# Tail of the first phase reordered on the tensor engine: last relation tiles, first scale spread, filler matmuls and the vector engine's x_lo order

A Trainium2 kernel in raw Bass, reviewed for correctness before it was run.

## The reference

~~~python
import numpy as np
import jax
import jax.numpy as jnp
def _softmax(x, axis=-1):
    return jax.nn.softmax(x, axis=axis)
def _gelu(x):
    return jax.nn.gelu(x, approximate=True)
def _silu(x):
    return jax.nn.silu(x)
def _sigmoid(x):
    return jax.nn.sigmoid(x)
def _layernorm(x, axis=-1, eps=1e-05):
    m = jnp.mean(x, axis=axis, keepdims=True)
    v = jnp.var(x, axis=axis, keepdims=True)
    return (x - m) / jnp.sqrt(v + eps)
def _scatter_add(tgt, idx, src, axis=0):
    return tgt.at[idx].add(src)
def _segment_sum(src, seg, n):
    return jax.ops.segment_sum(src, seg, n)
kernel_name = 'mk_adaln_ffn_d1_seqx_r2_1dd338'
def setup_inputs(seed: int=0):
    np.random.seed(seed)
    _w = jnp.asarray
    def _rec_inputs():
        import jax
        import jax.numpy as jnp
        _rk = jax.random.key(seed)
        x = 0.000341 + 1 * jax.random.normal(jax.random.fold_in(_rk, 1), (4, 1024, 512), jnp.float32)
        _lenS = 1024 - jax.random.randint(jax.random.fold_in(_rk, 7), (4,), 0, max(1, 1024 // 4) + 1, jnp.int32)
        _lenS2 = 1024 - jax.random.randint(jax.random.fold_in(_rk, 8), (4,), 0, max(1, 1024 // 4) + 1, jnp.int32)
        cond_512 = -0.003599 + 1.01223 * jax.random.normal(jax.random.fold_in(_rk, 11), (4, 256), jnp.float32)
        return (x, cond_512)
    x, cond_512 = _rec_inputs()
    def _L0_cond_setup():
        import jax, jax.numpy as jnp
        import numpy as np
        B, L, D = (8, 1024, 512)
        key = jax.random.key(seed)
        k0, k1, k2, k3 = jax.random.split(key, 4)
        hidden0 = jax.random.normal(k0, (B, D // 2), dtype=jnp.float32)
        hidden1 = jax.random.normal(k1, (B, D // 2), dtype=jnp.float32)
        x = jax.random.normal(k2, (B, L, D), dtype=jnp.float32)
        W = jax.random.normal(k3, (3 * D, D), dtype=jnp.float32) * (1.0 / np.sqrt(3 * D))
        b = jnp.zeros((D,), dtype=jnp.float32)
        return {'hidden0': hidden0, 'hidden1': hidden1, 'x': x, 'W': W, 'b': b}
    _L0_cond_all = _L0_cond_setup()
    _L0_cond_in = {k: v for k, v in _L0_cond_all.items() if k in ('W', 'b')}
    del _L0_cond_all
    def _L0_ffn_setup():
        import jax, jax.numpy as jnp
        import numpy as np
        EPS = 1e-08
        def _ste(x, q):
            return x + jax.lax.stop_gradient(q - x)
        def quant_act_uint8(x):
            s = jax.lax.stop_gradient(jnp.maximum(jnp.max(x), EPS)) / 255.0
            q = jnp.clip(jnp.round(x / s), 0.0, 255.0) * s
            return (_ste(x, q), s)
        def quant_weight_int8_perchannel(w):
            s = jax.lax.stop_gradient(jnp.maximum(jnp.max(jnp.abs(w), axis=1, keepdims=True), EPS)) / 127.0
            q = jnp.clip(jnp.round(w / s), -128.0, 127.0) * s
            return (_ste(w, q), s[:, 0])
        def quant_bias_int32(b, s_in, s_w):
            s = jax.lax.stop_gradient(s_in * s_w)
            q = jnp.round(b / s) * s
            return _ste(b, q)
        def quant_linear(x, w, b):
            xq, s_in = quant_act_uint8(x)
            wq, s_w = quant_weight_int8_perchannel(w)
            bq = quant_bias_int32(b, s_in, s_w)
            return jnp.einsum('btd,fd->btf', xq, wq) + bq
        key = jax.random.key(seed)
        k1, k2, k3, k4, k5 = jax.random.split(key, 5)
        B, S, D, F = (4, 1024, 512, 2048)
        return {'x': jax.random.normal(k1, (B, S, D), dtype=jnp.float32), 'w1': jax.random.normal(k2, (F, D), dtype=jnp.float32) * (1.0 / np.sqrt(D)), 'b1': jax.random.normal(k3, (F,), dtype=jnp.float32) * 0.01, 'w2': jax.random.normal(k4, (D, F), dtype=jnp.float32) * (1.0 / np.sqrt(F)), 'b2': jax.random.normal(k5, (D,), dtype=jnp.float32) * 0.01}
    _L0_ffn_all = _L0_ffn_setup()
    _L0_ffn_in = {k: v for k, v in _L0_ffn_all.items() if k in ('w1', 'b1', 'w2', 'b2')}
    del _L0_ffn_all
    return {'x': x, 'cond_512': cond_512, 'L0_cond_W': _L0_cond_in['W'], 'L0_cond_b': _L0_cond_in['b'], 'L0_ffn_w1': _L0_ffn_in['w1'], 'L0_ffn_b1': _L0_ffn_in['b1'], 'L0_ffn_w2': _L0_ffn_in['w2'], 'L0_ffn_b2': _L0_ffn_in['b2']}
def reference(x, cond_512, L0_cond_W, L0_cond_b, L0_ffn_w1, L0_ffn_b1, L0_ffn_w2, L0_ffn_b2):
    import jax
    import jax.numpy as jnp
    def _L0_cond_ref(hidden0, hidden1, x, W, b):
        import jax, jax.numpy as jnp
        import numpy as np
        B, L, D = (8, 1024, 512)
        hidden = jnp.concatenate([hidden0, hidden1], axis=-1)
        x_mean = jnp.mean(x, axis=1, keepdims=True)
        ones_L = jnp.ones((1, L, 1), dtype=x.dtype)
        fused = jnp.concatenate([x, x_mean * ones_L, hidden[:, None, :] * ones_L], axis=-1)
        relation = jax.nn.relu(jnp.einsum('bld,do->blo', fused, W) + b)
        return relation
    def _L0_ffn_ref(x, w1, b1, w2, b2):
        import jax, jax.numpy as jnp
        import numpy as np
        EPS = 1e-08
        def _ste(x, q):
            return x + jax.lax.stop_gradient(q - x)
        def quant_act_uint8(x):
            s = jax.lax.stop_gradient(jnp.maximum(jnp.max(x), EPS)) / 255.0
            q = jnp.clip(jnp.round(x / s), 0.0, 255.0) * s
            return (_ste(x, q), s)
        def quant_weight_int8_perchannel(w):
            s = jax.lax.stop_gradient(jnp.maximum(jnp.max(jnp.abs(w), axis=1, keepdims=True), EPS)) / 127.0
            q = jnp.clip(jnp.round(w / s), -128.0, 127.0) * s
            return (_ste(w, q), s[:, 0])
        def quant_bias_int32(b, s_in, s_w):
            s = jax.lax.stop_gradient(s_in * s_w)
            q = jnp.round(b / s) * s
            return _ste(b, q)
        def quant_linear(x, w, b):
            xq, s_in = quant_act_uint8(x)
            wq, s_w = quant_weight_int8_perchannel(w)
            bq = quant_bias_int32(b, s_in, s_w)
            return jnp.einsum('btd,fd->btf', xq, wq) + bq
        h = jax.nn.relu(quant_linear(x, w1, b1))
        return quant_linear(h, w2, b2)
    x = x + _L0_ffn_ref(_L0_cond_ref(cond_512, cond_512, x, L0_cond_W, L0_cond_b), L0_ffn_w1, L0_ffn_b1, L0_ffn_w2, L0_ffn_b2)
    return x
_drawn_inputs = setup_inputs
def setup_inputs(seed=0):
    import zlib
    import numpy as np
    out = dict(_drawn_inputs(seed))
    spreads = {'L0_cond_b': (0.0, 0.1)}
    factors = {'L0_ffn_b1': 8.0, 'L0_ffn_b2': 6.253}
    for name, (base, spread) in spreads.items():
        noise = np.random.default_rng([zlib.crc32(name.encode()), seed]).standard_normal(out[name].shape)
        drawn = base * np.exp(spread * noise) if base else spread * noise
        out[name] = jnp.asarray(drawn.astype(out[name].dtype))
    for name, factor in factors.items():
        out[name] = (out[name] * factor).astype(out[name].dtype)
    return out
~~~

## The kernel before

This version passed the check below.

~~~python
from contextlib import ExitStack
import concourse.bass as bass
from concourse import mybir
ALU = mybir.AluOpType
ACT = mybir.ActivationFunctionType
AX = mybir.AxisListType
F32 = mybir.dt.float32
F32R = mybir.dt.float32r
BF16 = mybir.dt.bfloat16
I32 = mybir.dt.int32
I16 = mybir.dt.int16
I8 = mybir.dt.int8
U8 = mybir.dt.uint8
P = 128
TB = 512
EPS = 1e-8
LOWEST = -3.0e38
INT_EDGE = 2.0 ** 31
BANKS = 8
def adaln_quantized_ffn(nc, x, cond, cond_w, cond_b, w1, b1, w2, b2, out):
    B, S, D = x.shape
    C = cond.shape[1]
    F = w1.shape[0]
    T = B * S
    NB = T // TB
    KD = D // P
    FT = F // P
    TJ = TB // P
    KC = 2 * KD
    CK = C // P
    Q = P // 4
    SLOTS = NB // 2
    FQ = FT // 4
    WC = 4 * D
    HB = FT * TB
    assert S == 2 * TB and D == TB and F == WC and NB == 2 * B == 2 * KD and NB % 4 == 0
    x_blocks = x.rearrange("b s d -> (b s) d").rearrange("(n p j) d -> n p (j d)", p=P, j=TJ)
    out_blocks = out.rearrange("b s d -> (b s) d").rearrange("(n p j) d -> n p (j d)", p=P, j=TJ)
    cw_rows = cond_w.rearrange("(k p) o -> p k o", p=P)
    w1_chunks = w1.rearrange("(c j p) d -> c p j d", p=P, j=4)
    w2_chunks = w2.rearrange("(c p) f -> c p f", p=P)
    spill = nc.dram_tensor("hidden_spill", [SLOTS, P, HB], F32, kind="Internal").ap()
    with ExitStack() as ctx:
        def sb(name, shape, dt=F32, stack=ctx):
            return stack.enter_context(nc.sbuf_tensor(name, shape, dt))
        def sem(name):
            return ctx.enter_context(nc.semaphore(name))
        ident = sb("ident", [P, P])
        ident_bf = sb("ident_bf", [P, P], BF16)
        ones_row = sb("ones_row", [1, P])
        fold = sb("fold", [P, B])
        condb_col = sb("condb_col", [P, KD])
        b1_col = sb("b1_col", [P, FT])
        xsum = sb("xsum", [P, NB * KD])
        raw_max = sb("raw_max", [P, NB * KD])
        bias1 = sb("bias1", [P, KD, B])
        bias1_inv = sb("bias1_inv", [P, KD, B])
        top1 = sb("top1", [P, B, KD])
        col = sb("col", [P, 1])
        peak = sb("peak", [1, 1])
        s_in = sb("s_in", [P, 1])
        s_in_inv = sb("s_in_inv", [P, 1])
        wmax = sb("wmax", [P, 2, 4])
        winv = sb("winv", [P, 2, 4])
        sw1 = sb("sw1", [P, FT])
        sw2 = sb("sw2", [P, KD])
        s1 = sb("s1", [P, FT])
        s1_inv = sb("s1_inv", [P, FT])
        qb1 = sb("qb1", [P, FT])
        qb1_t = sb("qb1_t", [P, FT])
        qb1_i = sb("qb1_i", [P, FT], I32)
        hmax = sb("hmax", [P, FT])
        htop = sb("htop", [P, FT])
        s_h = sb("s_h", [P, 1])
        s_h_inv = sb("s_h_inv", [P, 1])
        s_quant = sb("s_quant", [P, FT])
        s2_b = sb("s2_b", [P, D])
        b2_b = sb("b2_b", [P, D])
        steps = sb("steps", [P, 2, 4, TB], I16)
        w1_t = sb("w1_t", [P, KD, F], BF16)
        w2_t = sb("w2_t", [P, FT, D], BF16)
        pool_r = sb("pool_r", [P, NB * 1024])
        pool_q = sb("pool_q", [P, 2 * WC])
        with ExitStack() as first:
            x_in = sb("x_in", [P, 2, TJ, D], F32, first)
            x_hi = sb("x_hi", [P, 2, KD, TB], F32R, first)
            x_lo = sb("x_lo", [P, 2, KD, TB], F32R, first)
            cw_hi = sb("cw_hi", [P, KD, D], F32R, first)
            cw_lo = sb("cw_lo", [P, KD, D], F32R, first)
        hidden = sb("hidden", [P, SLOTS * HB])
        raw = hidden[:, 2 * HB:4 * HB]
        cw_in = pool_r[:, 0:KD * D].rearrange("p (k o) -> p k o", k=KD)
        cw_rest = pool_r[:, KD * D:3 * KD * D].rearrange("p (k o) -> p k o", k=KC)
        w_steps = pool_r[:, 3 * KD * D:3 * KD * D + WC // 4].bitcast(I8)
        w_bf = pool_r[:, 3 * KD * D + WC // 4:3 * KD * D + WC // 4 + WC // 2].bitcast(BF16)
        rows = pool_r[:, 15 * WC // 4:4 * WC]
        cond_rows = rows[0:B, 0:C].rearrange("b (k p) -> b k p", k=CK)
        condb_rows = rows[0:KD, C:C + P]
        b1_rows = rows[0:FT, C + P:C + 2 * P]
        bias_in = rows[:, 0:(KD + CK) * Q].rearrange("p (k q) -> p k q", q=Q)
        act_q = pool_r[:, :].bitcast(BF16)
        x_res = pool_r
        w_in = pool_q[:, :].rearrange("p (b c) -> p b c", b=2)
        hid_q = [w1_t[:, :, :].rearrange("p k f -> p (k f)").rearrange("p (f t) -> p f t", t=TB),
                 pool_q[:, :].bitcast(BF16).rearrange("p (f t) -> p f t", t=TB)]
        bias_parts = steps[:, 0, 0:2, :].bitcast(F32).rearrange("p a b -> p (a b)")
        b2_tmp = steps[:, 1, 0:2, :].bitcast(F32).rearrange("p a b -> p (a b)")
        steps_u8 = steps[:, :, :, :].bitcast(U8).rearrange("p a b t -> p (a b t)")
        bank = [ctx.enter_context(nc.psum_tensor(f"bank{i}", [P, 512], F32)) for i in range(BANKS)]
        XT = bank[0:4]
        REL = bank[4:6]
        WT = [bank[6][:, :].bitcast(BF16), bank[7][:, :].bitcast(BF16)]
        x0_landed = sem("x0_landed")
        x_landed = [sem("x_landed0"), sem("x_landed1")]
        cw_landed = [sem(f"cw_landed{k}") for k in range(KD)]
        rest_landed = sem("rest_landed")
        rows_landed = sem("rows_landed")
        b2_landed = sem("b2_landed")
        w_landed = [sem("w_landed0"), sem("w_landed1")]
        zeroed = sem("zeroed")
        ident_ready = sem("ident_ready")
        dve_step = sem("dve_step")
        cols_turned = sem("cols_turned")
        cw_hi_ready = sem("cw_hi_ready")
        cw_lo_ready = sem("cw_lo_ready")
        x_turned = sem("x_turned")
        hi_ready = sem("hi_ready")
        lo_ready = sem("lo_ready")
        rel_done = sem("rel_done")
        rel_taken = sem("rel_taken")
        winv_ready = sem("winv_ready")
        sw_ready = sem("sw_ready")
        w_steps_ready = sem("w_steps_ready")
        w_bf_ready = sem("w_bf_ready")
        w_turned = sem("w_turned")
        w_taken = sem("w_taken")
        mean_ready = sem("mean_ready")
        bias_done = sem("bias_done")
        parts_ready = sem("parts_ready")
        top_ready = sem("top_ready")
        top_turned = sem("top_turned")
        peak_ready = sem("peak_ready")
        peak_spread = sem("peak_spread")
        s_in_ready = sem("s_in_ready")
        act_steps_ready = sem("act_steps_ready")
        first_act_ready = sem("first_act_ready")
        act_q_ready = sem("act_q_ready")
        sw2_spread = sem("sw2_spread")
        sw2_copied = sem("sw2_copied")
        h_done = sem("h_done")
        h_taken = sem("h_taken")
        spilled = [sem("spilled0"), sem("spilled1")]
        reloaded = [sem("reloaded0"), sem("reloaded1")]
        xres_landed = [sem("xres_landed0"), sem("xres_landed1")]
        s_quant_ready = sem("s_quant_ready")
        steps_ready = sem("steps_ready")
        first_hid_ready = sem("first_hid_ready")
        hid_ready = sem("hid_ready")
        y_done = sem("y_done")
        y_taken = sem("y_taken")
        sums_ready = sem("sums_ready")
        stored = [sem("stored0"), sem("stored1")]
        last_pieces = [(j, bank[TJ + j], slice(0, D)) for j in range(TJ - 1)]
        last_pieces += [(TJ - 1, bank[BANKS - 1], slice(0, D // 2)), (TJ - 1, bank[0], slice(D // 2, D))]
        block = ctx.enter_context(nc.Block())
        @block.sync
        def _(sp):
            def load_x(n, par):
                sp.dma_start(x_in[:, par, :, :].rearrange("p j d -> p (j d)"),
                             x_blocks[bass.ds(n, 1), :, :].rearrange("a p c -> (a p) c")
                             ).then_inc(x_landed[par], 16)
            def load_w(chunks, n, par):
                dst = w_in[:, par, :]
                src = chunks[bass.ds(n, 1)]
                if chunks is w1_chunks:
                    dst = dst.rearrange("p (j d) -> p j d", j=4)
                    src = src.rearrange("a p j d -> (a p) j d")
                else:
                    src = src.rearrange("a p f -> (a p) f")
                sp.dma_start(dst, src).then_inc(w_landed[par], 16)
            def load_half(h, landed):
                half = slice(h * TJ // 2, (h + 1) * TJ // 2)
                sp.dma_start(x_in[:, 0, half, :].rearrange("p j d -> p (j d)"),
                             x_blocks[0, :, half.start * D:half.stop * D]).then_inc(landed, 16)
            def load_cw(chunks):
                for k in chunks:
                    sp.dma_start(cw_in[:, k, :], cw_rows[:, k, :]).then_inc(cw_landed[k], 16)
            load_half(0, x0_landed)
            load_cw(range(KD // 2))
            load_half(1, x_landed[0])
            sp.dma_start(cond_rows, cond.rearrange("b (k p) -> b k p", p=P)).then_inc(rows_landed, 16)
            sp.dma_start(condb_rows, cond_b.rearrange("(k p) -> k p", p=P)).then_inc(rows_landed, 16)
            sp.dma_start(b1_rows, b1.rearrange("(k p) -> k p", p=P)).then_inc(rows_landed, 16)
            load_cw(range(KD // 2, KD))
            load_x(1, 1)
            load_w(w1_chunks, 0, 0)
            load_w(w1_chunks, 1, 1)
            sp.dma_start(cw_rest, cw_rows[:, KD:3 * KD, :]).then_inc(rest_landed, 16)
            sp.dma_start(b2_b[:, :], b2.partition_broadcast(P)).then_inc(b2_landed, 16)
            for par in range(2):
                sp.sem_inc(spilled[par], 16)
                sp.sem_inc(reloaded[par], 16)
            for n in range(2):
                sp.wait_ge(x_turned, KD * (n + 1))
                load_x(n + 2, n)
                sp.wait_ge(w_steps_ready, 4 * (n + 1))
                load_w(w1_chunks, n + 2, n)
            with sp.Fori(1, 3) as it:
                for par in range(2):
                    n = 2 * it + par
                    sp.wait_ge(x_turned, KD * (n + 1))
                    load_x(n + 2, par)
                    sp.wait_ge(w_steps_ready, 4 * (n + 1))
                    load_w(w2_chunks, n - 2, par)
            with sp.Fori(0, SLOTS // 2) as it:
                for par in range(2):
                    n = 2 * it + par
                    sp.wait_ge(spilled[par], 16 + 16 * FQ * it)
                    for q in range(FQ):
                        sp.wait_ge(h_taken, BANKS + FT * n + 4 * (q + 1))
                        sp.dma_start(
                            spill[bass.ds(n, 1), :, q * 4 * TB:(q + 1) * 4 * TB].rearrange("a p c -> (a p) c"),
                            hidden[:, bass.ds(n * HB + q * 4 * TB, 4 * TB)]).then_inc(spilled[par], 16)
            for i in range(SLOTS):
                sp.wait_ge(h_done, FT * (2 * i + 2))
                sp.wait_ge(xres_landed[i % 2], 16 * (i // 2))
                sp.dma_start(x_res[:, i * WC:(i + 1) * WC], x_blocks[i + SLOTS]).then_inc(xres_landed[i % 2], 16)
            for par in range(2):
                sp.wait_ge(spilled[par], 16 + 16 * FQ * SLOTS // 2)
            def reload(n, it, par):
                sp.wait_ge(reloaded[par], 16 + 16 * FQ * it)
                for q in range(FQ):
                    sp.wait_ge(hid_ready, 2 + FQ * n + q + 1)
                    sp.dma_start(
                        hidden[:, bass.ds(n * HB + q * 4 * TB, 4 * TB)],
                        spill[bass.ds(n, 1), :, q * 4 * TB:(q + 1) * 4 * TB].rearrange("a p c -> (a p) c")
                    ).then_inc(reloaded[par], 16)
            def store(n, slot, blk, par):
                sp.wait_ge(y_taken, 2 + n + 1)
                sp.dma_start(out_blocks[bass.ds(blk, 1), :, :].rearrange("a p c -> (a p) c"),
                             x_res[:, bass.ds(slot * WC, WC)]).then_inc(stored[par], 16)
            with sp.Fori(0, SLOTS // 2) as it:
                for par in range(2):
                    reload(2 * it + par, it, par)
                for par in range(2):
                    n = 2 * it + par
                    store(n, n, n + SLOTS, par)
                    sp.wait_ge(stored[par], 16 * (it + 1))
                    sp.wait_ge(xres_landed[par], 16 * (SLOTS // 2 + it))
                    sp.dma_start(x_res[:, bass.ds(n * WC, WC)],
                                 x_blocks[bass.ds(n, 1), :, :].rearrange("a p c -> (a p) c")
                                 ).then_inc(xres_landed[par], 16)
            for n in range(SLOTS - 1):
                store(n + SLOTS, n, n, n % 2)
            n = SLOTS - 1
            for i, (j, _, cols) in enumerate(last_pieces):
                sp.wait_ge(y_taken, 2 + NB - 1 + i + 1)
                sp.dma_start(out_blocks[n, :, j * D + cols.start:j * D + cols.stop],
                             x_res[:, n * WC + j * D + cols.start:n * WC + j * D + cols.stop]
                             ).then_inc(stored[1], 16)
            sp.wait_ge(stored[0], 16 * SLOTS)
            sp.wait_ge(stored[1], 16 * (SLOTS - 1 + len(last_pieces)))
        @block.gpsimd
        def _(pool):
            pool.memset(ident[:, :], 0.0).then_inc(zeroed, 1)
            pool.memset(ident_bf[:, :], 0.0).then_inc(zeroed, 1)
            pool.wait_ge(zeroed, 2)
            for m in (ident, ident_bf):
                pool.affine_select(out=m[:, :], in_=m[:, :], compare_op=ALU.not_equal, fill=1.0, base=0,
                                   pattern=[[-1, P]], channel_multiplier=1).then_inc(ident_ready, 1)
        @block.tensor
        def _(pe):
            pe.sem_inc(w_turned, 1)
            pe.wait_ge(ident_ready, 2)
            def keep_warm(products, moving, free_bank=bank[2]):
                for _ in range(products):
                    pe.matmul(free_bank[:, 0:moving.shape[-1]], ident_bf[:, :], moving, start=True, stop=True)
            def turn_x(n, it, par):
                pe.wait_ge(x_landed[par], 16 * (it + 1))
                for k in range(KD):
                    pe.wait_ge(lo_ready, KD * (n - 1) + k + 1)
                    for j in range(TJ):
                        mm = pe.transpose(XT[k][:, j * P:(j + 1) * P], x_in[:, par, j, k * P:(k + 1) * P],
                                          ident[:, :])
                    mm.then_inc(x_turned, 1)
            def relation(n, par, ot):
                pe.wait_ge(rel_taken, KD * n + ot + 1)
                for k in range(KD):
                    if ot == 0:
                        pe.wait_ge(lo_ready, KD * n + k + 1)
                        pe.wait_ge(cw_lo_ready, k + 1)
                    for m, (w, v) in enumerate(((cw_hi, x_hi), (cw_hi, x_lo), (cw_lo, x_hi))):
                        mm = pe.matmul(REL[ot % 2][:, :], w[:, k, ot * P:(ot + 1) * P], v[:, par, k, :],
                                       start=(k == 0 and m == 0), stop=(k == KD - 1 and m == 2))
                mm.then_inc(rel_done, 1)
            def turn_w(n, half):
                if half == 0:
                    pe.wait_ge(w_bf_ready, 1 + n + 1)
                pe.wait_ge(w_taken, 1 + 2 * n + half)
                for t in range(8):
                    c = (8 * half + t) * P
                    mm = pe.transpose(WT[half][:, t * P:(t + 1) * P], w_bf[:, c:c + P], ident_bf[:, :])
                mm.then_inc(w_turned, 1)
            for h, landed in enumerate((x0_landed, x_landed[0])):
                keep_warm((40, 16)[h], ident_bf[:, :], REL[0])
                pe.wait_ge(landed, 16)
                for k in range(KD):
                    for j in range(h * TJ // 2, (h + 1) * TJ // 2):
                        mm = pe.transpose(XT[k][:, j * P:(j + 1) * P], x_in[:, 0, j, k * P:(k + 1) * P],
                                          ident[:, :])
                    if h == 1:
                        mm.then_inc(x_turned, 1)
            pe.wait_ge(rows_landed, 48)
            turned = bank[7]
            for k in range(CK):
                pe.transpose(turned[:, k * B:(k + 1) * B], cond_rows[:, k, :], ident[0:B, 0:B])
            pe.transpose(turned[:, 64:64 + KD], condb_rows, ident[0:KD, 0:KD])
            pe.transpose(turned[:, 128:128 + FT], b1_rows, ident[0:FT, 0:FT]).then_inc(cols_turned, 1)
            with pe.Fori(0, NB // 2 - 1) as it:
                for par in range(2):
                    n = 2 * it + par
                    relation(n, par, 0)
                    turn_x(n + 1, it + par, 1 - par)
                    for ot in range(1, KD):
                        relation(n, par, ot)
                    for half in range(2):
                        turn_w(n, half)
            n = NB - 2
            relation(n, 0, 0)
            turn_x(n + 1, NB // 2 - 1, 1)
            for ot in range(1, KD):
                relation(n, 0, ot)
            for half in range(2):
                turn_w(n, half)
            pe.wait_ge(mean_ready, 2)
            pe.wait_ge(lo_ready, KD * (NB - 1) + 1)
            pe.wait_ge(rest_landed, 16)
            for k in range(KC):
                v = bias_in[:, k if k < KD else KD + (k - KD) % CK, :]
                mm = pe.matmul(XT[0][(k % 4) * Q:(k % 4 + 1) * Q, :], v, cw_rest[:, k, :],
                               start=(k < 4), stop=(k >= KC - 4))
            mm.then_inc(bias_done, 1)
            n = NB - 1
            for ot in range(2):
                relation(n, 1, ot)
            pe.wait_ge(lo_ready, KD * NB)
            pe.wait_ge(parts_ready, 1)
            for k in range(KD):
                mm = pe.matmul(XT[3][:, k * B:(k + 1) * B], bias_parts[:, k * P:(k + 1) * P], fold[:, :],
                               start=True, stop=True)
            mm.then_inc(bias_done, 1)
            relation(n, 1, 2)
            for half in range(2):
                turn_w(n, half)
            pe.wait_ge(sw_ready, NB)
            for k in range(KD):
                mm = pe.matmul(XT[2][:, k * P:(k + 1) * P], sw2[:, k:k + 1].to_broadcast([P, P]),
                               ident[:, :], start=True, stop=True)
            mm.then_inc(sw2_spread, 1)
            relation(n, 1, KD - 1)
            def spread_peak(count):
                keep_warm(6, w2_t[:, 0, :])
                pe.wait_ge(top_ready, count)
                pe.transpose(XT[0][0:1, 0:P], col[:, :], ident[:, :]).then_inc(top_turned, 1)
                keep_warm(2, w2_t[:, 0, :])
                pe.wait_ge(peak_ready, count)
                pe.matmul(XT[1][:, 0:1], ones_row[:, :], peak[:, :], start=True, stop=True
                          ).then_inc(peak_spread, 1)
                keep_warm(8, w2_t[:, 0, :])
            pe.wait_ge(sw2_copied, 1)
            pe.wait_ge(w_taken, 2 + 2 * NB)
            spread_peak(1)
            pe.wait_ge(sw2_copied, 1)
            def product1(n, ft):
                pe.wait_ge(h_taken, FT * n + ft + 1)
                for k in range(KD):
                    mm = pe.matmul(bank[ft % BANKS][:, :], w1_t[:, k, ft * P:(ft + 1) * P],
                                   act_q[:, bass.ds(n * (KD * TB) + k * TB, TB)],
                                   start=(k == 0), stop=(k == KD - 1))
                mm.then_inc(h_done, 1)
            pe.wait_ge(h_taken, BANKS)
            for k in range(KD):
                pe.wait_ge(first_act_ready, k + 1)
                for ft in range(BANKS):
                    mm = pe.matmul(bank[ft][:, :], w1_t[:, k, ft * P:(ft + 1) * P], act_q[:, k * TB:(k + 1) * TB],
                                   start=(k == 0), stop=(k == KD - 1))
                    if k == KD - 1:
                        mm.then_inc(h_done, 1)
            for ft in range(BANKS, FT):
                product1(0, ft)
            for blocks in ((1, SLOTS), (SLOTS, NB)):
                with pe.Fori(*blocks) as n:
                    pe.wait_ge(act_q_ready, 1 + n + 1)
                    for ft in range(FT):
                        product1(n, ft)
            pe.wait_ge(h_taken, FT * (NB - 1) + BANKS + 11)
            spread_peak(2)
            pe.sem_inc(y_done, 1)
            def product2(n, par, tiles, first=False):
                for ft in range(FT):
                    if first and ft < 4:
                        pe.wait_ge(first_hid_ready, ft + 1)
                    elif ft % 4 == 0:
                        pe.wait_ge(hid_ready, 2 + FQ * n + ft // 4 + 1)
                    for j in tiles:
                        mm = pe.matmul(bank[TJ * par + j][:, :], hid_q[par][:, ft, j * P:(j + 1) * P],
                                       w2_t[:, ft, :], start=(ft == 0), stop=(ft == FT - 1))
                mm.then_inc(y_done, 1)
            for n in range(2):
                pe.wait_ge(y_taken, n + 1)
                product2(n, n, range(TJ), first=(n == 0))
            with pe.Fori(1, NB // 2 - 1) as it:
                for par in range(2):
                    pe.wait_ge(y_taken, 2 * it + par + 1)
                    product2(2 * it + par, par, range(TJ))
            pe.wait_ge(y_taken, NB - 2 + 1)
            product2(NB - 2, 0, range(TJ))
            pe.wait_ge(y_taken, NB - 1 + 1)
            for i, (j, y_bank, cols) in enumerate(last_pieces):
                if i == TJ:
                    pe.wait_ge(y_taken, NB + 1)
                for ft in range(FT):
                    if i == 0 and ft % 4 == 0:
                        pe.wait_ge(hid_ready, 2 + FQ * (NB - 1) + ft // 4 + 1)
                    mm = pe.matmul(y_bank[:, cols], hid_q[1][:, ft, j * P:(j + 1) * P], w2_t[:, ft, cols],
                                   start=(ft == 0), stop=(ft == FT - 1))
                mm.then_inc(y_done, 1)
        @block.scalar
        def _(act):
            def take_hi(n, par, chunks=range(KD)):
                for k in chunks:
                    act.wait_ge(x_turned, KD * n + k + 1)
                    act.activation(x_hi[:, par, k, :], XT[k][:, :], ACT.Copy,
                                   accum_out=xsum[:, bass.ds(n * KD + k, 1)]).then_inc(hi_ready, 1)
            def quantize_w(n, par, w2_rows):
                act.wait_ge(winv_ready, n + 1)
                act.wait_ge(w_bf_ready, 1 + n)
                for j in range(4):
                    act.activation(w_steps[:, j * D:(j + 1) * D], w_in[:, par, j * D:(j + 1) * D], ACT.Copy,
                                   scale=winv[:, par, 0 if w2_rows else j:1 if w2_rows else j + 1]).then_inc(w_steps_ready, 1)
            def take_w1(n, half):
                act.wait_ge(w_turned, 1 + 2 * n + half + 1)
                for j in range(2):
                    ft = 4 * n + 2 * half + j
                    ins = act.activation(
                        w1_t[:, :, bass.ds(ft * P, P)],
                        WT[half][:, j * KD * P:(j + 1) * KD * P].rearrange("p (k f) -> p k f", k=KD), ACT.Copy)
                ins.then_inc(w_taken, 1)
            def take_w2(n, half):
                act.wait_ge(w_turned, 1 + 2 * n + half + 1)
                act.activation(w2_t[:, 8 * half:8 * half + 8, bass.ds((n - KD) * P, P)],
                               WT[half][:, :].rearrange("p (f d) -> p f d", f=8), ACT.Copy
                               ).then_inc(w_taken, 1)
            act.sem_inc(act_q_ready, 2)
            act.sem_inc(act_steps_ready, SLOTS + 1)
            def take_cw(k):
                act.wait_ge(cw_landed[k], 16)
                act.activation(cw_hi[:, k, :], cw_in[:, k, :], ACT.Copy).then_inc(cw_hi_ready, 1)
            for k in range(KD // 2):
                take_cw(k)
            take_hi(0, 0, range(KD // 2))
            for k in range(KD // 2, KD):
                take_cw(k)
                take_hi(0, 0, [k])
            with act.Fori(0, KD // 2) as it:
                for par in range(2):
                    n = 2 * it + par
                    take_hi(n + 1, 1 - par)
                    quantize_w(n, par, False)
                    for half in range(2):
                        take_w1(n, half)
            for n in range(KD, NB):
                if n + 1 < NB:
                    take_hi(n + 1, (n + 1) % 2)
                quantize_w(n, n % 2, True)
                for half in range(2):
                    take_w2(n, half)
            act.wait_ge(sw2_spread, 1)
            act.activation(s2_b[:, :], XT[2][:, :], ACT.Copy).then_inc(sw2_copied, 1)
            act.wait_ge(s_in_ready, 1)
            act_steps = steps_u8[:, 0:KD * TB]
            def quantize_act(n, b):
                act.wait_ge(act_q_ready, 1 + n)
                for k in range(KD):
                    ins = act.activation(act_steps[:, k * TB:(k + 1) * TB],
                                         raw[:, bass.ds((n * KD + k) * TB, TB)], ACT.Identity,
                                         scale=s_in_inv[:, 0:1], bias=bias1_inv[:, k, bass.ds(b, 1)])
                ins.then_inc(act_steps_ready, 1)
                act.wait_ge(act_steps_ready, SLOTS + 1 + n + 1)
                act.activation(act_q[:, bass.ds(n * (KD * TB), KD * TB)], act_steps, ACT.Copy
                               ).then_inc(act_q_ready, 1)
            quantize_act(1, 0)
            with act.Fori(1, B) as b:
                for par in range(2):
                    quantize_act(2 * b + par, b)
            def quantize_hidden(n, slot, q):
                act.wait_ge(hid_ready, FQ * n + q + 1)
                for f in range(4):
                    ft = 4 * q + f
                    ins = act.activation(steps[:, q % 2, f, :], hidden[:, bass.ds(slot * HB + ft * TB, TB)],
                                         ACT.Copy, scale=s_quant[:, ft:ft + 1])
                ins.then_inc(steps_ready, 1)
            act.wait_ge(s_quant_ready, 1)
            act.sem_inc(steps_ready, 1)
            for q in range(1, FQ):
                quantize_hidden(0, 0, q)
            for q in range(FQ):
                quantize_hidden(1, 1, q)
            with act.Fori(2, SLOTS) as slot:
                for q in range(FQ):
                    quantize_hidden(slot, slot, q)
            with act.Fori(0, SLOTS // 2) as it:
                for par in range(2):
                    slot = 2 * it + par
                    act.wait_ge(reloaded[par], 16 + 16 * FQ * (it + 1))
                    for q in range(FQ):
                        quantize_hidden(SLOTS + slot, slot, q)
        @block.vector
        def _(dve):
            done = [0]
            def step(ins):
                done[0] += 1
                ins.then_inc(dve_step, 1)
                dve.wait_ge(dve_step, done[0])
            def mark(ins):
                done[0] += 1
                ins.then_inc(dve_step, 1)
                return done[0]
            def take_lo(n, par, chunks=range(KD)):
                for k in chunks:
                    dve.wait_ge(hi_ready, KD * n + k + 1)
                    dve.tensor_tensor(x_lo[:, par, k, :], XT[k][:, :], x_hi[:, par, k, :].bitcast(F32),
                                      ALU.subtract).then_inc(lo_ready, 1)
            def take_relation(n, ot):
                dve.wait_ge(rel_done, KD * n + ot + 1)
                dve.tensor_scalar(raw[:, bass.ds((n * KD + ot) * TB, TB)], REL[ot % 2][:, :], 1.0, None,
                                  ALU.mult, ALU.max, accum_out=raw_max[:, bass.ds(n * KD + ot, 1)]
                                  ).then_inc(rel_taken, 1)
            def scale_w(n, it, par, w2_rows):
                base = done[0] + 2 * n
                cols = 1 if w2_rows else 4
                dve.wait_ge(w_landed[par], 16 * (it + 1))
                dve.tensor_reduce(wmax[:, par, 0:cols], w_in[:, par, :].rearrange("p (j d) -> p j d", j=cols),
                                  AX.X, ALU.max, apply_absolute_value=True).then_inc(dve_step, 1)
                dve.wait_ge(dve_step, base + 1)
                dve.tensor_scalar(wmax[:, par, 0:cols], wmax[:, par, 0:cols], EPS, 1.0 / 127.0, ALU.max, ALU.mult
                                  ).then_inc(dve_step, 1)
                dve.wait_ge(dve_step, base + 2)
                dve.tensor_copy(sw2[:, bass.ds(n - KD, 1)] if w2_rows else sw1[:, bass.ds(4 * n, 4)],
                                wmax[:, par, 0:cols]).then_inc(sw_ready, 1)
                dve.reciprocal(winv[:, par, 0:cols], wmax[:, par, 0:cols]).then_inc(winv_ready, 1)
            def cast_w(n):
                dve.wait_ge(w_steps_ready, 4 * (n + 1))
                dve.wait_ge(w_turned, 1 + 2 * n)
                dve.tensor_copy(w_bf, w_steps).then_inc(w_bf_ready, 1)
            step(dve.memset(ones_row[:, :], 1.0))
            step(dve.memset(hmax[:, :], LOWEST))
            step(dve.memset(raw_max[:, :], LOWEST))
            dve.sem_inc(rel_taken, 2)
            dve.sem_inc(w_bf_ready, 1)
            def take_cw_lo(k):
                dve.wait_ge(cw_landed[k], 16)
                dve.wait_ge(cw_hi_ready, k + 1)
                dve.tensor_tensor(cw_lo[:, k, :], cw_in[:, k, :], cw_hi[:, k, :].bitcast(F32), ALU.subtract
                                  ).then_inc(cw_lo_ready, 1)
            for k in range(KD // 2):
                take_cw_lo(k)
            take_lo(0, 0, range(KD // 2))
            for k in range(KD // 2, KD):
                take_cw_lo(k)
                take_lo(0, 0, [k])
            dve.wait_ge(ident_ready, 1)
            step(dve.tensor_reduce(fold[:, :], ident[:, :].rearrange("p (g q) -> p q g", q=Q)[:, 0:B, :],
                                   AX.X, ALU.add))
            dve.wait_ge(cols_turned, 1)
            step(dve.memset(rows[:, 0:(KD + CK) * Q], 0.0))
            step(dve.tensor_copy(bias_in[:, KD:KD + CK, 0:B],
                                 bank[7][:, 0:CK * B].rearrange("p (k b) -> p k b", k=CK)))
            step(dve.tensor_copy(condb_col[:, :], bank[7][:, 64:64 + KD]))
            dve.tensor_copy(b1_col[:, :], bank[7][:, 128:128 + FT]).then_inc(w_taken, 2)
            def phase1_block(n, it, par, w2_rows, last, means=False):
                if last:
                    scale_w(n, it, par, w2_rows)
                    dve.wait_ge(bias_done, 1)
                    dve.tensor_copy(bias_parts, XT[0][:, :]).then_inc(parts_ready, 1)
                    take_relation(n, 0)
                else:
                    take_relation(n, 0)
                    scale_w(n, it, par, w2_rows)
                    take_lo(n + 1, 1 - par)
                take_relation(n, 1)
                if last:
                    cast_w(n)
                    done[0] += 2 * NB
                    dve.wait_ge(bias_done, 2)
                    for k in range(KD):
                        ins = dve.tensor_scalar(bias1[:, k, :], XT[3][:, k * B:(k + 1) * B],
                                                condb_col[:, k:k + 1], None, ALU.add)
                    step(ins)
                take_relation(n, 2)
                if not last:
                    cast_w(n)
                if last:
                    dve.wait_ge(rel_taken, 2 + NB * KD - 1)
                    step(dve.tensor_tensor(top1[:, :, :], by_batch[:, 0], by_batch[:, 1], ALU.max))
                    step(dve.tensor_tensor(top1[:, :, :], top1[:, :, :],
                                           bias1[:, :, :].rearrange("p k b -> p b k"), ALU.add))
                    step(dve.tensor_reduce(col[:, :], top1[:, :, :], AX.XY, ALU.max))
                elif means:
                    halves = xsum[:, :].rearrange("p (b h k) -> p h k b", h=2, k=KD)
                    dve.wait_ge(hi_ready, NB * KD)
                    dve.tensor_tensor(bias_in[:, 0:KD, 0:B], halves[:, 0], halves[:, 1], ALU.add
                                      ).then_inc(mean_ready, 1)
                    dve.wait_ge(mean_ready, 1)
                    dve.tensor_scalar(bias_in[:, 0:KD, 0:B], bias_in[:, 0:KD, 0:B], 1.0 / S, None, ALU.mult
                                      ).then_inc(mean_ready, 1)
                take_relation(n, 3)
            by_batch = raw_max[:, :].rearrange("p (b h k) -> p h b k", h=2, k=KD)
            with dve.Fori(0, KD // 2) as it:
                for par in range(2):
                    phase1_block(2 * it + par, it, par, False, False)
            for n in range(KD, NB - 1):
                phase1_block(n, n // 2, n % 2, True, False, means=(n == NB - 2))
            phase1_block(NB - 1, NB // 2 - 1, 1, True, True)
            def scale_of(count, scale, inverse):
                dve.wait_ge(top_turned, count)
                row = XT[0][0:1, 0:P]
                dve.tensor_scalar(row, row, 1.0 / 255.0, EPS / 255.0, ALU.mult, ALU.max, accum_out=peak[:, :]
                                  ).then_inc(peak_ready, 1)
                dve.wait_ge(peak_spread, count)
                inverted = mark(dve.reciprocal(inverse[:, :], XT[1][:, 0:1]))
                copied = mark(dve.tensor_copy(scale[:, :], XT[1][:, 0:1]))
                return inverted, copied
            n = NB - 1
            dve.wait_ge(rel_taken, 2 + NB * KD)
            dve.tensor_scalar(col[:, :], raw_max[:, NB * KD - 1:NB * KD], bias1[:, KD - 1, B - 1:B], col[:, 0:1],
                              ALU.add, ALU.max).then_inc(top_ready, 1)
            _, copied = scale_of(1, s_in, s_in_inv)
            dve.wait_ge(dve_step, copied)
            dve.sem_inc(h_taken, BANKS)
            for k in range(KD):
                step(dve.tensor_scalar(steps[:, 1, k, :], raw[:, k * TB:(k + 1) * TB], bias1[:, k, 0:1],
                                       s_in_inv[:, 0:1], ALU.add, ALU.mult))
                dve.tensor_scalar(act_q[:, k * TB:(k + 1) * TB], steps[:, 1, k, :], 0.0, 255.0,
                                  ALU.max, ALU.min).then_inc(first_act_ready, 1)
                if k == 0:
                    dve.tensor_scalar(bias1_inv[:, :, :], bias1[:, :, :], s_in_inv[:, 0:1], None, ALU.mult
                                      ).then_inc(s_in_ready, 1)
            dve.sem_inc(act_steps_ready, 1)
            def rounded(value, as_int, kept):
                step(dve.tensor_copy(as_int, value))
                step(dve.tensor_scalar(kept, value, -INT_EDGE, INT_EDGE, ALU.max, ALU.min))
                step(dve.tensor_tensor(value, value, kept, ALU.subtract))
                step(dve.tensor_tensor(value, value, as_int, ALU.add))
            step(dve.tensor_scalar(s1[:, :], sw1[:, :], s_in[:, 0:1], None, ALU.mult))
            step(dve.reciprocal(s1_inv[:, :], s1[:, :]))
            step(dve.tensor_tensor(qb1[:, :], b1_col[:, :], s1_inv[:, :], ALU.mult))
            rounded(qb1[:, :], qb1_i[:, :], qb1_t[:, :])
            def take_h(n, slot, spill_wait):
                if spill_wait is None:
                    dve.wait_ge(act_steps_ready, 1 + SLOTS * slot)
                else:
                    dve.wait_ge(*spill_wait)
                dve.wait_ge(h_taken, BANKS + FT * n)
                for ft in range(FT):
                    dve.wait_ge(h_done, FT * n + ft + 1)
                    dve.tensor_scalar(hidden[:, bass.ds(slot * HB + ft * TB, TB)], bank[ft % BANKS][:, :],
                                      qb1[:, ft:ft + 1], hmax[:, ft:ft + 1], ALU.add, ALU.max,
                                      accum_out=hmax[:, ft:ft + 1]).then_inc(h_taken, 1)
            with dve.Fori(0, SLOTS) as slot:
                take_h(slot, slot, None)
            dve.wait_ge(b2_landed, 16)
            dve.wait_ge(sw2_copied, 1)
            step(dve.reciprocal(b2_tmp, s2_b[:, :]))
            step(dve.tensor_tensor(b2_b[:, :], b2_b[:, :], b2_tmp, ALU.mult))
            with dve.Fori(0, SLOTS // 2) as it:
                for par in range(2):
                    slot = 2 * it + par
                    take_h(SLOTS + slot, slot, (spilled[par], 16 + 16 * FQ * (it + 1)))
            dve.wait_ge(h_taken, BANKS + FT * NB)
            step(dve.tensor_tensor(htop[:, :], hmax[:, :], s1[:, :], ALU.mult))
            dve.tensor_reduce(col[:, :], htop[:, :], AX.X, ALU.max).then_inc(top_ready, 1)
            inverted, copied = scale_of(2, s_h, s_h_inv)
            dve.sem_inc(hid_ready, 2)
            dve.wait_ge(dve_step, inverted)
            dve.tensor_scalar(s_quant[:, :], s1[:, :], s_h_inv[:, 0:1], None, ALU.mult
                              ).then_inc(s_quant_ready, 1)
            dve.wait_ge(s_quant_ready, 1)
            def cast_hidden(n, q, par):
                dve.wait_ge(steps_ready, FQ * n + q + 1)
                if q == 0:
                    dve.wait_ge(y_done, n)
                dve.tensor_scalar(hid_q[par][:, 4 * q:4 * q + 4, :], steps[:, q % 2, :, :], 0.0, 255.0,
                                  ALU.max, ALU.min).then_inc(hid_ready, 1)
            last_x = (SLOTS - 1) * WC
            def finish_last():
                for i, (j, y_bank, cols) in enumerate(last_pieces):
                    y, xs = y_bank[:, cols], x_res[:, last_x + j * D + cols.start:last_x + j * D + cols.stop]
                    dve.wait_ge(y_done, NB - 1 + 2 + i)
                    step(dve.tensor_tensor(y, y, s2_b[:, cols], ALU.mult))
                    dve.tensor_tensor(xs, xs, y, ALU.add).then_inc(y_taken, 1)
            def finish(n, par, slot, landed, casts=()):
                xs = [x_res[:, bass.ds(slot * WC + j * D, D)] for j in range(TJ)]
                ys = [bank[TJ * par + j][:, :] for j in range(TJ)]
                dve.wait_ge(xres_landed[par], landed)
                for j in range(TJ):
                    dve.tensor_tensor(xs[j], xs[j], b2_b[:, :], ALU.add).then_inc(sums_ready, 1)
                dve.wait_ge(y_done, n + 2)
                for j in range(TJ):
                    dve.tensor_tensor(ys[j], ys[j], s2_b[:, :], ALU.mult).then_inc(sums_ready, 1)
                for q in casts:
                    cast_hidden(n + 2, q, par)
                for j in range(TJ):
                    dve.wait_ge(sums_ready, 2 * TJ * n + TJ + j + 1)
                    ins = dve.tensor_tensor(xs[j], xs[j], ys[j], ALU.add)
                ins.then_inc(y_taken, 1)
            dve.sem_inc(y_taken, 1)
            for f in range(4):
                step(dve.tensor_scalar(steps[:, 0, f, :], hidden[:, f * TB:(f + 1) * TB], s_quant[:, f:f + 1],
                                       None, ALU.mult))
                dve.tensor_scalar(hid_q[0][:, f, :], steps[:, 0, f, :], 0.0, 255.0, ALU.max, ALU.min
                                  ).then_inc(first_hid_ready, 1)
            dve.wait_ge(first_hid_ready, 4)
            dve.sem_inc(hid_ready, 1)
            dve.wait_ge(dve_step, copied)
            cast_hidden(0, 1, 0)
            step(dve.tensor_scalar(s2_b[:, :], s2_b[:, :], s_h[:, 0:1], None, ALU.mult))
            step(dve.tensor_scalar(b2_b[:, :], b2_b[:, :], s_h_inv[:, 0:1], None, ALU.mult))
            cast_hidden(0, 2, 0)
            rounded(b2_b[:, :], bank[4][:, :].bitcast(I32), bank[5][:, :])
            dve.sem_inc(y_taken, 1)
            cast_hidden(0, 3, 0)
            step(dve.tensor_tensor(b2_b[:, :], b2_b[:, :], s2_b[:, :], ALU.mult))
            with dve.Fori(0, SLOTS // 2) as it:
                for par in range(2):
                    n = 2 * it + par
                    for q in range(FQ):
                        cast_hidden(n + 1, q, 1 - par)
                    finish(n, par, n, 16 * (it + 1))
            for slot in range(SLOTS - 2):
                n = SLOTS + slot
                for q in range(FQ):
                    cast_hidden(n + 1, q, (n + 1) % 2)
                finish(n, n % 2, slot, 16 * (SLOTS // 2 + slot // 2 + 1), casts=(0, 1) if n == NB - 3 else ())
            dve.wait_ge(xres_landed[1], 16 * SLOTS)
            for j in range(TJ):
                xs = x_res[:, last_x + j * D:last_x + (j + 1) * D]
                x_summed = mark(dve.tensor_tensor(xs, xs, b2_b[:, :], ALU.add))
            dve.wait_ge(dve_step, x_summed)
            for q in range(2, FQ):
                cast_hidden(NB - 1, q, 1)
            finish(NB - 2, 0, SLOTS - 2, 16 * SLOTS)
            finish_last()
    return nc
_INS = ['x', 'cond_512', 'L0_cond_W', 'L0_cond_b', 'L0_ffn_w1', 'L0_ffn_b1', 'L0_ffn_w2', 'L0_ffn_b2']
def kernel(**inputs):
    import numpy as _np
    import concourse.bacc as _bacc
    from concourse import mybir as _mybir
    from concourse.bass_utils import run_bass_kernel_spmd as _run
    nc = _bacc.Bacc("TRN2", target_bir_lowering=False, num_devices=1, dynamic_dma_scratch_size=1024)
    arrays, args = {}, []
    for name in _INS:
        a = _np.ascontiguousarray(inputs[name])
        arrays[f"in_{name}_dram"] = a
        args.append(nc.dram_tensor(f"in_{name}_dram", a.shape, _mybir.dt.from_np(a.dtype), kind="ExternalInput").ap())
    shape = inputs['x'].shape
    args.append(nc.dram_tensor("out_dram", shape, _mybir.dt.float32, kind="ExternalOutput").ap())
    adaln_quantized_ffn(nc, *args)
    r = _run(nc, [arrays], core_ids=[0])
    return r.results[0]["out_dram"]
~~~

## The change

The change shortens the path to the first activation scale. The last two relation tiles of the last block now run back to back, and the peak is transposed and broadcast before the `sw2` spread. Filler matmuls that keep the PE clock up take an explicit free bank and stream `w1_t`, which is complete earlier than `w2_t`. On the vector engine the last `x_lo` chunk of the next block moves behind `take_relation(n, 1)`, so that a REL bank is freed sooner.

~~~diff
--- before.py
+++ after.py
@@ -271,9 +271,9 @@
         @block.tensor
         def _(pe):
             pe.sem_inc(w_turned, 1)
             pe.wait_ge(ident_ready, 2)
-            def keep_warm(products, moving, free_bank=bank[2]):
+            def keep_warm(products, moving, free_bank):
                 for _ in range(products):
                     pe.matmul(free_bank[:, 0:moving.shape[-1]], ident_bf[:, :], moving, start=True, stop=True)
             def turn_x(n, it, par):
                 pe.wait_ge(x_landed[par], 16 * (it + 1))
@@ -348,29 +348,29 @@
             for k in range(KD):
                 mm = pe.matmul(XT[3][:, k * B:(k + 1) * B], bias_parts[:, k * P:(k + 1) * P], fold[:, :],
                                start=True, stop=True)
             mm.then_inc(bias_done, 1)
-            relation(n, 1, 2)
+            for ot in range(2, KD):
+                relation(n, 1, ot)
+            def spread_peak(count, free_bank):
+                pe.wait_ge(top_ready, count)
+                pe.transpose(XT[0][0:1, 0:P], col[:, :], ident[:, :]).then_inc(top_turned, 1)
+                keep_warm(2, w1_t[:, 0, 0:TB], free_bank)
+                pe.wait_ge(peak_ready, count)
+                pe.matmul(XT[1][:, 0:1], ones_row[:, :], peak[:, :], start=True, stop=True
+                          ).then_inc(peak_spread, 1)
             for half in range(2):
                 turn_w(n, half)
+            pe.wait_ge(rel_taken, 2 + NB * KD - 1)
+            keep_warm(1, w1_t[:, 0, 0:TB], bank[4])
+            spread_peak(1, bank[4])
             pe.wait_ge(sw_ready, NB)
             for k in range(KD):
                 mm = pe.matmul(XT[2][:, k * P:(k + 1) * P], sw2[:, k:k + 1].to_broadcast([P, P]),
                                ident[:, :], start=True, stop=True)
             mm.then_inc(sw2_spread, 1)
-            relation(n, 1, KD - 1)
-            def spread_peak(count):
-                keep_warm(6, w2_t[:, 0, :])
-                pe.wait_ge(top_ready, count)
-                pe.transpose(XT[0][0:1, 0:P], col[:, :], ident[:, :]).then_inc(top_turned, 1)
-                keep_warm(2, w2_t[:, 0, :])
-                pe.wait_ge(peak_ready, count)
-                pe.matmul(XT[1][:, 0:1], ones_row[:, :], peak[:, :], start=True, stop=True
-                          ).then_inc(peak_spread, 1)
-                keep_warm(8, w2_t[:, 0, :])
-            pe.wait_ge(sw2_copied, 1)
+            keep_warm(4, w1_t[:, 0, 0:TB], bank[4])
             pe.wait_ge(w_taken, 2 + 2 * NB)
-            spread_peak(1)
             pe.wait_ge(sw2_copied, 1)
             def product1(n, ft):
                 pe.wait_ge(h_taken, FT * n + ft + 1)
                 for k in range(KD):
@@ -393,9 +393,11 @@
                     pe.wait_ge(act_q_ready, 1 + n + 1)
                     for ft in range(FT):
                         product1(n, ft)
             pe.wait_ge(h_taken, FT * (NB - 1) + BANKS + 11)
-            spread_peak(2)
+            keep_warm(6, w1_t[:, 0, 0:TB], bank[2])
+            spread_peak(2, bank[2])
+            keep_warm(8, w1_t[:, 0, 0:TB], bank[2])
             pe.sem_inc(y_done, 1)
             def product2(n, par, tiles, first=False):
                 for ft in range(FT):
                     if first and ft < 4:
@@ -586,10 +588,12 @@
                     take_relation(n, 0)
                 else:
                     take_relation(n, 0)
                     scale_w(n, it, par, w2_rows)
-                    take_lo(n + 1, 1 - par)
+                    take_lo(n + 1, 1 - par, range(KD - 1))
                 take_relation(n, 1)
+                if not last:
+                    take_lo(n + 1, 1 - par, [KD - 1])
                 if last:
                     cast_w(n)
                     done[0] += 2 * NB
                     dve.wait_ge(bias_done, 2)
~~~

## The check

The check is the build for the chip, then a run in the instruction-level simulator with its race detector on. The run must end, and the outputs must be finite and agree with the reference within bounds. The ways it can end:

A. it passes
B. a data race: two accesses to the same memory (SBUF, PSUM or DRAM) that nothing orders, a PSUM bank conflict among them
C. a semaphore race: a wait that different increments can meet, or an increment or clear that is not ordered with a wait and can change what the wait sees
D. deadlock or hang: instructions wait on each other for ever, whether the build finds the cycle, the simulator stops, or the run times out
E. NaN or inf turns up in an output or on the way
F. wrong values: finite, but they differ from the reference by more than the check allows
G. a read of memory that was never written or still holds another tile's data, or an access out of bounds
H. the build refuses the kernel: no space, an operand or instruction that the hardware rules do not allow, or a check of the builder such as low-precision accumulation
I. the chip stops the program with an error

## The review, before the run

Sizes: NB=8, KD=4, FT=16, TB=512, BANKS=8.

**Relation tail.**
- `rel_taken` starts at 2. The relation of global index i waits for i+1, so it needs i-1 tiles taken.
- Index 31, now straight after index 30, needs 32. That means index 29 has left bank 5, and DVE takes it before anything that depends on `turn_w(7)`.
- DVE's `cast_w(7)` needs `w_turned` ≥ 15, which block 6 supplies.
- `bias_done` reaches 2 before `relation(7,1,2)`. No cycle.

**First spread.**
- The fillers write `bank[4]` after `rel_taken` ≥ 33, so index 30, its last user, has been taken. Index 31 sits in bank 5.
- XT[0] was last read for `bias_parts`, ahead of `parts_ready`. XT[1] is covered by `lo_ready` ≥ 32.
- `top_ready` does not depend on `sw2_spread`, so moving the `sw2` spread behind it cannot deadlock. ACT reaches `sw2_spread` after `take_w2(7)`, which PE has already fed.
- The fillers read `w1_t`. `turn_w(7,1)` waited `w_taken` ≥ 16, which is 2 + 8 w1 takes + 6 w2 takes, so every w1 write is ordered before the read.
- Before product1, `w_taken` ≥ 18, `sw2_copied` and `h_taken` ≥ 8 still protect banks 6/7, 2 and 0/1/5.

**Split `take_lo`.**
- `lo_ready` still counts k = 0..3 in order.
- `take_relation(n,1)` needs PE's `turn_x(n+1)`, which, apart from the load's `x_landed`, waits only for block n's `lo_ready`. Block n finished in the preceding call.
- ACT's `hi_ready` is independent of this. Safe.

**Second spread: banks.** PE waits `h_taken` ≥ 16·7+8+11, so tiles 0 to 10 of the last block are taken. Banks 0, 1 and 2 (ft 8, 9, 10) are free.

**Second spread: SBUF operand (least trusted).**
- The old helper streamed `w2_t[:, 0, :]`. The new line after the spread is `keep_warm(8, w1_t[:, 0, 0:TB], bank[2])`.
- `hid_q[0]` is a view of `w1_t`: `w1_t[:, :, :].rearrange("p k f -> p (k f)").rearrange("p (f t) -> p f t", t=TB)`. Its slice `hid_q[0][:, 0, :]` is flat elements 0..511, exactly the bytes of `w1_t[:, 0, 0:TB]`.
- The writer is DVE: `dve.tensor_scalar(hid_q[0][:, f, :], steps[:, 0, f, :], 0.0, 255.0, ...)` with f=0.
- Before that write DVE waits for `h_taken` (all of product1), `top_turned` 2, `peak_spread` 2, its own `dve_step`, and `s_quant_ready`. The last PE event among these is `peak_spread`, carried by the broadcast matmul.
- The six and two earlier fillers precede that matmul in PE order, so they are covered. The eight later ones are issued after it.
- The next PE signal is `pe.sem_inc(y_done, 1)`. DVE tests `y_done` only in `cast_hidden` with q == 0, and the first block's f loop bypasses that. PE waits `first_hid_ready` only inside product2, after the fillers.
- So eight PE reads and a DVE write of the same 1 KiB per partition have no order.

The overlap is also real in time. The Trainium skill's "TensorE: Matmul & The Clock Gate" gives about 216 ns per warm N=512 matmul, so eight take about 1.7 µs, or about 3.4 µs cold. In that window DVE runs a reciprocal, a copy, `s_quant` and one 512-wide quantise, roughly a microsecond or more, and then writes.

The values in bank 2 are thrown away, since product2 restarts it with `start=(ft == 0)`. The output would stay right and finite, so the fault would be reported by the race detector rather than the comparison.

**Other points.** The early calls `keep_warm((40, 16)[h], ident_bf[:, :], REL[0])` already pass a bank. The filler shape is [128,512] bf16 into one bank. No numerics change.

Chances: A 4%, B 91%, C 1%, D 1%, E 0.5%, F 1%, G 0.5%, H 0.5%, I 0.5%.

Forecast: B

## The result

The version failed with a data race.

~~~text
RaceCondition: Single-core race (core 0)
WRITE(w1_t) without proper synchronization with prior op READ(w1_t) which is PE instruction #1255, but this WRITE is only synchronized with PE instructions through #1247.
Prior Instruction I-1432 :  PE Matmult out=[dt.float32@bank2_set:[[512, 128], [1, 512]]] in=[dt.bfloat16@w1_t_set:[[8192, 128], [1, 512]], dt.bfloat16@ident_bf_set:[[128, 128], [1, 128]]] start_tensor_calc=True stop_tensor_calc=True tile_size=(128, 128) tile_position=(0, 0) 
Current Instruction I-3712 : DVE TensorScalarPtr wait:S[dve_step]>=46 out=[dt.bfloat16@w1_t_set:[[8192, 128], [1, 512]]] in=[dt.int16@steps_set:[[4096, 128], [1, 512]], 0, 255] op0=AluOpType.max reverse0=False op1=AluOpType.min reverse1=False apply_transpose=False is_tensor_scalar_addr=False is_scalar_tensor_tensor=False is_tensor_tensor_scan=False negate_second_output=False  update:S[first_hid_ready]++1
~~~

## The repair

A later version passed the same check. Against the failing version:

~~~diff
--- before.py
+++ after.py
@@ -351,10 +351,10 @@
             mm.then_inc(bias_done, 1)
             for ot in range(2, KD):
                 relation(n, 1, ot)
-            def spread_peak(count, free_bank):
+            def spread_peak(count, moving, free_bank):
                 pe.wait_ge(top_ready, count)
                 pe.transpose(XT[0][0:1, 0:P], col[:, :], ident[:, :]).then_inc(top_turned, 1)
-                keep_warm(2, w1_t[:, 0, 0:TB], free_bank)
+                keep_warm(2, moving, free_bank)
                 pe.wait_ge(peak_ready, count)
                 pe.matmul(XT[1][:, 0:1], ones_row[:, :], peak[:, :], start=True, stop=True
                           ).then_inc(peak_spread, 1)
@@ -362,7 +362,7 @@
                 turn_w(n, half)
             pe.wait_ge(rel_taken, 2 + NB * KD - 1)
             keep_warm(1, w1_t[:, 0, 0:TB], bank[4])
-            spread_peak(1, bank[4])
+            spread_peak(1, w1_t[:, 0, 0:TB], bank[4])
             pe.wait_ge(sw_ready, NB)
             for k in range(KD):
                 mm = pe.matmul(XT[2][:, k * P:(k + 1) * P], sw2[:, k:k + 1].to_broadcast([P, P]),
@@ -394,9 +394,9 @@
                     for ft in range(FT):
                         product1(n, ft)
             pe.wait_ge(h_taken, FT * (NB - 1) + BANKS + 11)
-            keep_warm(6, w1_t[:, 0, 0:TB], bank[2])
-            spread_peak(2, bank[2])
-            keep_warm(8, w1_t[:, 0, 0:TB], bank[2])
+            keep_warm(6, w2_t[:, 0, :], bank[2])
+            spread_peak(2, w2_t[:, 0, :], bank[2])
+            keep_warm(8, w2_t[:, 0, :], bank[2])
             pe.sem_inc(y_done, 1)
             def product2(n, par, tiles, first=False):
                 for ft in range(FT):
~~~

## Why

**The fault.** `hid_q[0]` is not a buffer of its own. It is `w1_t[:, :, :].rearrange("p k f -> p (k f)").rearrange("p (f t) -> p f t", t=TB)`, so `hid_q[0][:, 0, :]` is flat elements 0 to 511 of each partition. That is exactly `w1_t[:, 0, 0:TB]`. The change made the fillers of the second scale spread read those bytes:

`keep_warm(8, w1_t[:, 0, 0:TB], bank[2])`

Before the change they read `w2_t[:, 0, :]`, which nothing writes again at that point.

**The two sides.**
- PE order is six fillers, the transpose, two fillers, the broadcast matmul with `.then_inc(peak_spread, 1)`, eight fillers, then `pe.sem_inc(y_done, 1)`.
- DVE leaves `scale_of(2, s_h, s_h_inv)` once `peak_spread` is 2. It then computes `s_quant` and enters the `for f in range(4)` loop, which writes `hid_q[0][:, f, :]`.
- Between `peak_spread` and the f=0 write, DVE waits only for its own semaphores. Its first wait on `y_done` comes after that loop.

**The message, counted out.** The write shown has `wait:S[dve_step]>=46`. The steps on `dve_step` are:

| Steps | Running total |
|---|---|
| three memsets | 3 |
| `fold` | 4 |
| `rows`, `bias_in`, `condb_col` | 7 |
| `2 * NB` from `scale_w` | 23 |
| `bias1` | 24 |
| `top1` twice and `col` | 27 |
| first `scale_of` | 29 |
| four activation steps | 33 |
| `s1`, `s1_inv`, `qb1` | 36 |
| `rounded` | 40 |
| the two `b2` steps | 42 |
| `htop` | 43 |
| second `scale_of` | 45 |
| quantise with f=0 | 46 |

So the write is the f=0 one, the only one of the four that overlaps the filler operand. It is ordered with PE "only ... through #1247", and the unordered read is #1255. The difference is eight, the number of fillers after the broadcast. Reading #1247 as the `peak_spread` matmul and #1255 as the eighth filler is an inference, but the count fits.

**The repair.** The line that removes the reported race is `keep_warm(8, w2_t[:, 0, :], bank[2])`. The last writers of `w2_t` are the `take_w2` calls. PE waited for all of them with `pe.wait_ge(w_taken, 2 + 2 * NB)` before product1, and afterwards nothing writes `w2_t`. The conflicting access is gone, so this is a cure and not a silencing.

The other second-spread edits, `keep_warm(6, w2_t[:, 0, :], bank[2])` and `spread_peak(2, w2_t[:, 0, :], bank[2])`, move fillers that the broadcast matmul already ordered before the DVE write. They are not needed for this message.

The new `moving` argument lets the first spread keep `w1_t`. There `w2_t` would not do: at that point PE has waited only for `w_taken` 16, and the last block's `take_w2` may still be writing columns of `w2_t[:, 0, :]`. The first spread's behaviour is unchanged.

Changing the last filler line alone should also pass (not run). The relation reorder and the split `take_lo` stayed in the version that passed, so they play no part. How far the two accesses overlapped in simulated time is not shown.

## On a chip

The code suggests no damage to the output: the racing matmuls write only `bank[2]`, and `product2` later overwrites that whole bank with `start=(ft == 0)`, so stale or half-written operand bytes are thrown away. That a first matmul overwrites rather than adds rests on the Trainium skill's "PSUM — Partial Sum Buffer"; no chip run is shown, so the run above shows only the checker's objection.

## The review in hindsight

The forecast was right in letter and place. The deciding step was expanding the view: `hid_q[0][:, 0, :]` "is flat elements 0..511, exactly the bytes of `w1_t[:, 0, 0:TB]`". Splitting the fillers at the `peak_spread` matmul then cleared eight of the sixteen and left the other eight, which matches the gap from #1247 to #1255.

One statement is wrong. The review says DVE "tests `y_done` only in `cast_hidden` with q == 0", but `finish` and `finish_last` also wait on it (`dve.wait_ge(y_done, n + 2)`). Both come after the f=0 write in DVE order, so the conclusion stands.

The overlap in time was an estimate that the verdict did not need. The missing order is enough.

## What to carry to other kernels

When the operand of a filler instruction changes, find every view of the new buffer and look for its next writer, even if the filler's result is thrown away. A discarded result does not excuse the read from the race detector. Instructions issued after the last signal the writer waits for are not covered by that signal, so split a group of fillers at each semaphore increment. A helper called in two phases may need a different operand in each, because the buffer that is stable in one phase can be in use in the other.
